# A change to a kernel

A Trainium2 kernel in raw Bass. Each change is traced through the code before it is run; then its result is given, and at the end why.

## The inputs

From the reference program:

~~~python
kernel_name = 'mk_dlrm_tower_d1_rec_r8_039e06'
~~~

The reference program's inputs, by name, type and shape:

~~~text
dense_ctx: float32 [512, 16]
ids: int32 [512, 32]
tbl_0: float32 [125000, 64]
tbl_1: float32 [1000, 64]
tbl_2: float32 [1250, 64]
tbl_3: float32 [125000, 64]
tbl_4: float32 [12500, 64]
tbl_5: float32 [1000, 64]
tbl_6: float32 [1000, 64]
tbl_7: float32 [1250, 64]
tbl_8: float32 [12500, 64]
tbl_9: float32 [1250, 64]
tbl_10: float32 [1250, 64]
tbl_11: float32 [125000, 64]
tbl_12: float32 [1250, 64]
tbl_13: float32 [1250, 64]
tbl_14: float32 [1000, 64]
tbl_15: float32 [1250, 64]
tbl_16: float32 [12500, 64]
tbl_17: float32 [1000, 64]
tbl_18: float32 [1000, 64]
tbl_19: float32 [1250, 64]
tbl_20: float32 [1000, 64]
tbl_21: float32 [12500, 64]
tbl_22: float32 [1250, 64]
tbl_23: float32 [12500, 64]
tbl_24: float32 [12500, 64]
tbl_25: float32 [1250, 64]
tbl_26: float32 [1250, 64]
tbl_27: float32 [1000, 64]
tbl_28: float32 [12500, 64]
tbl_29: float32 [1250, 64]
tbl_30: float32 [1250, 64]
tbl_31: float32 [1000, 64]
W_top1: float32 [272, 512]
b_top1: float32 [512]
W_top2: float32 [512, 256]
b_top2: float32 [256]
W_top3: float32 [256, 1]
L0_rec_W0: float32 [128, 1024]
L0_rec_b0: float32 [128]
L0_rec_W1: float32 [128, 4096]
L0_rec_b1: float32 [128]
~~~

## The kernel

This version passes the check below.

~~~python
from contextlib import ExitStack
import numpy as np
import concourse.bass as bass
from concourse import mybir
B, F, DE, H = 512, 32, 64, 128
P = 128
NC = B // P
HF = F // 2
NS = HF // 2
NX = HF * HF
NBK = 2 * NS
BW = HF + 4
NP = NBK * BW
NQ = 4
CW = NP // NQ
TB = HF + 1
NT = NBK // NQ * TB
NN = NT + 1
BP = P // 2
KB = 4
NK = BP // KB
NJ = NK // 2
KP = 2 * KB
XW = HF + NS
PPS = 2
F1, F2 = 512, 256
DC = 16
NG = 4
NDT = (NN + 3) // 4
VORDER = [*[("cross", m) for m in range(HF, F)], *[("near", m) for m in range(HF)],
          *[("near", m) for m in range(HF, F)], *[("cross", m) for m in range(HF)]]
V_BY_DVE = (24, 26, 28, 30, 48, 50, 52, 54)
X_BEHIND_V = {25: 0, 48: 1, 63: 2}
DORDER = (*range(9, 17), *range(9), 17)
D_BY_DVE = (9, 11, 13, 15, 17)
WARM = 10
XPAIR = {1: 0, 3: 1, 5: 2}
TILES = {1: (5, 4, 4, 4, 4, 4), 2: (5, 5, 5, 5, 5, 5), 3: (5, 5, 5, 5, 5, 5)}
AHEAD, BEHIND = (40, 35, 35), 12
XFIELDS = F // NG
LAYER = {6: "h1", 7: "h2"}
def bank_uses():
    uses = [(("x", 0, g), 4 + g % 2) for g in range(NG)]
    later = []
    for c in range(NC):
        for j in range(NJ):
            if c and j in LAYER:
                later.append((LAYER[j], c - 1, 0))
            if c < NC - 1 and j in XPAIR:
                later.append(("x", c + 1, XPAIR[j]))
        if c:
            later.append(("y", c - 1, 0))
        if c < NC - 1:
            later.append(("x", c + 1, NG - 1))
    return uses + [(use, 4 + i % 2) for i, use in enumerate(later)]
def build(nc, ids, tables, near_a, near_b, cross_a, cross_b, w1t, w0z, b0, b1, ctxt, wt1, bt1, wt2, bt2, wt3, out):
    f32, i32 = mybir.dt.float32, mybir.dt.int32
    ALU, ACT = mybir.AluOpType, mybir.ActivationFunctionType
    with ExitStack() as ctx:
        def sb(name, shape, dt=f32):
            return ctx.enter_context(nc.sbuf_tensor(name, shape, dt))
        def sem(name):
            return ctx.enter_context(nc.semaphore(name))
        xt_n, u_n = BP * 2 * XW, CW * P
        U_AT = 2 * xt_n
        D_AT = U_AT + u_n
        MAIN_N = U_AT + 2 * u_n
        main = sb("main", [P, MAIN_N])
        XT = main[:, 0:U_AT].rearrange("p (c b m) -> p c b m", c=2, m=2 * XW)
        U = main[:, U_AT:MAIN_N].rearrange("p (c n h b) -> p c n h b", c=2, h=2, b=BP)
        W1T = main[:, U_AT:U_AT + F * H].rearrange("p (m o) -> p m o", m=F)
        near_at = U_AT + F * H
        NEAR, NEAR_B = [main[:, near_at + i * NQ * NN:near_at + (i + 1) * NQ * NN].rearrange("p (q n) -> p q n", q=NQ)
                        for i in range(2)]
        cross_at = near_at + 2 * NQ * NN
        CROSS, CROSS_B = [main[:, cross_at + i * NX:cross_at + (i + 1) * NX] for i in range(2)]
        assert cross_at + 2 * NX <= D_AT and NN <= CW
        D = main[:, D_AT:D_AT + NN * P].rearrange("p (n q m) -> p n q m", q=NQ, m=F)
        coef = sb("coef", [P, NN * H])
        DT = coef[:, :].rearrange("p (n o) -> p n o", o=H)
        FX = coef[:, 0:F * NX].rearrange("p (m n) -> p m n", m=F)
        def in_main(at, dims):
            return bass.AP(main[:, 0:1].tensor, at, [[MAIN_N, P]] + dims)
        def in_fx(at, dims):
            return bass.AP(coef[:, 0:1].tensor, at, [[NN * H, P]] + dims)
        PP = sb("PP", [P, PPS, KP, NP])
        W0Z = sb("W0Z", [P, 8, H])
        ZT = sb("ZT", [P, 2, P])
        XG = sb("XG", [P, F, DE])
        WT1, WT1C, WT2 = sb("WT1", [P, 2, F1]), sb("WT1C", [P, F1]), sb("WT2", [P, 4, F2])
        H1, H2, Y = sb("H1", [P, 4, P]), sb("H2", [P, 2, P]), sb("Y", [1, B])
        CTX = sb("CTX", [P, B])
        ident = sb("ident", [P, P])
        idx = sb("idx", [P, NC, F], i32)
        b0s, b1s = sb("b0s", [P, 1]), sb("b1s", [P, 1])
        b64 = sb("b64", [P, 2])
        bt1s, bt2s, wt3s = sb("bt1s", [P, 4]), sb("bt2s", [P, 2]), sb("wt3s", [P, 2])
        psum = ctx.enter_context(nc.psum_tensor("psum", [P, 8, 512], f32))
        bank = [psum[:, i, :] for i in range(8)]
        XP = bank[7][:, 0:KP * F].rearrange("p (b m) -> p b m", m=F)
        def in_xp(at, dims):
            return bass.AP(psum[:, 0, 0:1].tensor, 7 * 512 + at, [[8 * 512, P]] + dims)
        ids_in, cross_in, near_in, small_in = sem("ids_in"), sem("cross_in"), sem("near_in"), sem("small_in")
        w1_in = [sem(f"w1_in{i}") for i in range(8)]
        w0z_in, mlp_in = sem("w0z_in"), sem("mlp_in")
        id_zero, id_done = sem("id_zero"), sem("id_done")
        gathered = [sem(f"gathered{i}") for i in range(NG)]
        zeroed, padded = sem("zeroed"), sem("padded")
        cross_sum, near_sum, b_sum = sem("cross_sum"), sem("near_sum"), sem("b_sum")
        v_mm, v_act, v_dve = sem("v_mm"), sem("v_act"), sem("v_dve")
        moved = sem("moved")
        dt_mm, dt_act, dt_dve = sem("dt_mm"), sem("dt_act"), sem("dt_dve")
        pair_act = sem("pair_act")
        x_mm, x_act, x_dve = sem("x_mm"), sem("x_act"), sem("x_dve")
        xt_full = sem("xt_full")
        pp_ready, e_ready, xp_ready = sem("pp_ready"), sem("e_ready"), sem("xp_ready")
        t_mm, u_ev = sem("t_mm"), sem("u_ev")
        z_mm, z_ev = sem("z_mm"), sem("z_ev")
        h1_mm, h1_ev, h2_mm, h2_ev = sem("h1_mm"), sem("h1_ev"), sem("h2_mm"), sem("h2_ev")
        y_mm, y_ev, out_done = sem("y_mm"), sem("y_ev"), sem("out_done")
        pair_uses = bank_uses()
        pair_bank, pair_out, pair_before, last_use, layers_out = {}, {}, {}, {}, 0
        for use, to in pair_uses:
            pair_bank[use] = to
            if use[0] == "x":
                _, c, g = use
                pair_out[use] = [(x_act, NG * c + g + 1)]
                if c or g == NG - 1:
                    pair_out[use].append((x_dve, NG * (c - 1) + g + 2))
            else:
                layers_out += 1
                pair_out[use] = [(pair_act, layers_out)]
            if to in last_use:
                pair_before[use] = last_use[to]
            last_use[to] = use
        def x_out(engine, copy, c, g, p):
            engine.wait_ge(x_mm, NG * c + g + 1)
            src = bank[pair_bank["x", c, g]][BP * p:BP * p + BP, :].rearrange("d (i b) -> d b i", i=4)
            at = NS + XFIELDS * g + p
            for h in range(2):
                rows = slice(BP * h, BP * h + BP)
                last = copy(XT[rows, c % 2, :, at:at + XFIELDS - 1:2], src[:, rows, :])
            return last
        def wait_v(engine, n):
            dve_has = len([i for i in V_BY_DVE if i < n])
            engine.wait_ge(v_act, n - dve_has)
            if dve_has:
                engine.wait_ge(v_dve, dve_has)
        def wait_out(engine, use):
            for done, count in pair_out[use]:
                engine.wait_ge(done, count)
        def v_out(copy, n):
            what, m = VORDER[n]
            src = bank[n % 4]
            if what == "near":
                return copy(D[:, :, :, m].rearrange("p n q -> p q n"),
                            src[:, 0:NQ * NN].rearrange("p (q n) -> p q n", q=NQ))
            if m < HF:
                return copy(FX[:, m, :], src[:, 0:NX])
            return copy(FX[:, m, :].rearrange("p (j a) -> p a j", a=HF), src[:, 0:NX].rearrange("p (a j) -> p a j", a=HF))
        def coefficient_slot(n):
            return coef[:, 4 * n * H:min(4 * n + 4, NN) * H]
        block = ctx.enter_context(nc.Block())
        @block.sync
        def _(sp):
            sp.dma_start(idx[:, :, :], ids).then_inc(ids_in, 16)
            sp.dma_start(CROSS, cross_a).then_inc(cross_in, 16)
            sp.dma_start(CROSS_B, cross_b).then_inc(cross_in, 16)
            for i in (4, 5, 6, 7, 0, 1, 2, 3):
                sp.dma_start(W1T[:, 4 * i:4 * i + 4, :], w1t[:, 4 * i:4 * i + 4, :]).then_inc(w1_in[i], 16)
            sp.dma_start(W0Z[:, :, :], w0z).then_inc(w0z_in, 16)
            sp.dma_start(WT1[:, :, :], wt1[0:2 * P, :].rearrange("(k p) n -> p k n", p=P)).then_inc(mlp_in, 16)
            sp.wait_ge(padded, 2)
            sp.dma_start(WT1C[0:DC, :], wt1[2 * P:, :]).then_inc(mlp_in, 16)
            sp.dma_start(WT2[:, :, :], wt2.rearrange("(k p) n -> p k n", p=P)).then_inc(mlp_in, 16)
            sp.wait_ge(y_ev, 1)
            sp.dma_start(out.rearrange("b o -> o b"), Y[:, :]).then_inc(out_done, 16)
            sp.wait_ge(out_done, 16)
        @block.gpsimd
        def _(pool):
            pool.memset(ident[:, :], 0.0).then_inc(id_zero, 1)
            pool.wait_ge(id_zero, 1)
            pool.affine_select(out=ident[:, :], in_=ident[:, :], compare_op=ALU.not_equal, fill=1.0, base=0,
                               pattern=[[-1, P]], channel_multiplier=1).then_inc(id_done, 1)
            pool.wait_ge(ids_in, 16)
            for c in range(NC):
                for f in range(F):
                    g = f // XFIELDS
                    if c and f % XFIELDS == 0:
                        pool.wait_ge(gathered[g], 16 * XFIELDS * c)
                        pool.wait_ge(x_mm, NG * (c - 1) + g + 1)
                    pool.indirect_dma_start(
                        out=XG[:, f, :], out_offset=None, in_=tables[f],
                        in_offset=bass.IndirectOffsetOnAxis(ap=idx[:, c, f:f + 1], axis=0),
                    ).then_inc(gathered[g], 16)
        @block.vector
        def _(dve):
            v = nc.vector
            v.memset(CTX[:, :], 0.0).then_inc(padded, 1)
            v.memset(WT1C[:, :], 0.0).then_inc(padded, 1)
            dve.wait_ge(cross_in, 32)
            v.tensor_tensor(CROSS, CROSS, CROSS_B, ALU.add).then_inc(cross_sum, 1)
            ends = PP[:, :, :, :].rearrange("p s b (n w) -> p (s b) n w", w=BW)
            v.memset(ends[:, :, 0:1, BW - 1], 1.0).then_inc(zeroed, 1)
            v.memset(ends[:, :, 1:NBK, BW - 1], 0.0).then_inc(zeroed, 1)
            v.memset(NEAR[:, 1:NQ, NT:NN], 0.0).then_inc(zeroed, 1)
            dve.wait_ge(near_in, 48)
            other, other_b = [t[:, 0, 0:NT].rearrange("p (g n) -> p g n", g=2)[:, :, HF:] for t in (NEAR, NEAR_B)]
            v.tensor_tensor(other, other, other_b, ALU.add).then_inc(near_sum, 1)
            v.tensor_tensor(NEAR[:, 1:, 0:NT], NEAR[:, 1:, 0:NT], NEAR_B[:, 1:, 0:NT], ALU.add).then_inc(near_sum, 1)
            dve.wait_ge(small_in, 96)
            v.tensor_scalar_mul(b64[:, 0:1], b0s[:, :], float(DE)).then_inc(b_sum, 1)
            v.tensor_scalar_mul(b64[:, 1:2], b1s[:, :], float(DE)).then_inc(b_sum, 1)
            def move(half, second, f0, f1):
                m0, base = (0, HF * NX) if half else (HF, 0)
                turn = 1 if half else -1
                for s in range(1 if second else 0, NS):
                    start = f0 - turn * s if second else f0
                    wrap = (-turn * s) % HF
                    cuts = {start % HF, (start + f1 - f0 - 1) % HF + 1, wrap, 0, HF}
                    cuts = sorted(cuts)
                    for j0, j1 in zip(cuts, cuts[1:]):
                        field = (j0 + turn * s) % HF if second else j0
                        if not f0 <= field < f1:
                            continue
                        q, n = s // 2, (2 * half + s % 2) * TB + j0
                        d = in_main(D_AT + n * P + q * F + m0, [[P, j1 - j0], [1, HF]])
                        other = (j0 + turn * s) % HF
                        off = base + (other * NX + j0 * HF if second else j0 * NX + other * HF)
                        last = v.tensor_tensor(d, d, in_fx(off, [[NX + HF, j1 - j0], [1, HF]]), ALU.add)
                if f0 <= (NS if second else 0) < f1:
                    d = in_main(D_AT + (2 * half * TB + HF) * P + m0, [[F, NQ], [TB * P, 2], [1, HF]])
                    off = base + (NS * NX if second else NS * HF)
                    last = v.tensor_tensor(d, d, in_fx(off, [[2 * (NX + HF), NQ], [NX + HF, 2], [1, HF]]), ALU.add)
                last.then_inc(moved, 1)
            def coefficients_out(i):
                dve.wait_ge(dt_mm, i + 1)
                slot = coefficient_slot(DORDER[i])
                v.tensor_copy(slot, bank[i % 4][:, 0:slot.shape[1]]).then_inc(dt_dve, 1)
            def v_copies(n0, n1):
                for n in V_BY_DVE:
                    if n0 <= n < n1:
                        dve.wait_ge(v_mm, n + 1)
                        v_out(v.tensor_copy, n).then_inc(v_dve, 1)
            v_copies(0, F)
            wait_v(dve, F)
            move(1, False, 0, HF)
            dve.wait_ge(moved, 1)
            move(1, True, 0, HF)
            v_copies(F, 2 * F)
            wait_v(dve, 2 * F - NS)
            move(0, False, 0, NS)
            dve.wait_ge(moved, 3)
            move(0, True, 0, NS)
            wait_v(dve, 2 * F)
            dve.wait_ge(moved, 4)
            move(0, False, NS, HF)
            dve.wait_ge(moved, 5)
            move(0, True, NS, HF)
            for i in D_BY_DVE:
                coefficients_out(i)
            def repeat(c, b0, b1):
                if b0 == 0:
                    wait_out(dve, ("x", c, NG - 1))
                at = (c % 2) * xt_n + b0 * 2 * XW
                v.tensor_copy(in_main(at, [[2 * XW, b1 - b0], [NS + F, 2], [1, NS]]),
                              in_main(at + HF, [[2 * XW, b1 - b0], [NS, 2], [1, NS]])).then_inc(xt_full, 1)
                dve.wait_ge(xt_full, 2 * c + (1 if b0 == 0 else 2))
            def products(c, j):
                n = NJ * c + j
                if n >= PPS:
                    dve.wait_ge(t_mm, 2 * (n - PPS + 1))
                dve.wait_ge(xp_ready, n + 1)
                pp = PP[:, n % PPS].rearrange("p b (s w) -> p b s w", w=BW)
                parts = 1 if j else 2
                nb = KP // parts
                for i in range(parts):
                    lo = nb * i
                    x0 = (c % 2) * xt_n + (KP * j + lo) * 2 * XW + NS
                    for g in range(2):
                        at = x0 + g * HF
                        v.tensor_tensor(pp[:, lo:lo + nb, g * NS:(g + 1) * NS, 0:HF],
                                        in_xp(lo * F + g * HF, [[F, nb], [0, NS], [1, HF]]),
                                        in_main(at, [[2 * XW, nb], [2 * g - 1, NS], [1, HF]]), ALU.mult)
                    x = XT[:, c % 2, KP * j + lo:KP * j + lo + nb, NS:NS + F].rearrange("p b (g m) -> p b g m", g=2)
                    v.tensor_tensor(pp[:, lo:lo + nb, :, HF].rearrange("p b (g m) -> p b g m", g=2),
                                    XP[:, lo:lo + nb, :].rearrange("p b (g m) -> p b g m", g=2)[:, :, :, 0:NS],
                                    x[:, :, :, NS:HF], ALU.mult).then_inc(pp_ready, 2 // parts)
            for c in range(NC):
                x_out(dve, v.tensor_copy, c, NG - 1, 1).then_inc(x_dve, 1)
                repeat(c, 0, KP)
                for j in range(NJ):
                    products(c, j)
                    if j == 0:
                        repeat(c, KP, BP)
                    if c < NC - 1 and j - 2 in XPAIR:
                        x_out(dve, v.tensor_copy, c + 1, XPAIR[j - 2], 1).then_inc(x_dve, 1)
            for k in (1, 3):
                dve.wait_ge(h1_mm, 4 * (NC - 1) + k + 1)
                v.tensor_scalar(H1[:, k, :], bank[k][:, 0:P], bt1s[:, k:k + 1], 0.0, ALU.add, ALU.max).then_inc(h1_ev, 1)
            dve.wait_ge(h2_mm, 2 * NC)
            v.tensor_scalar(H2[:, 1, :], bank[5][:, 0:P], bt2s[:, 1:2], 0.0, ALU.add, ALU.max).then_inc(h2_ev, 1)
        @block.scalar
        def _(act):
            a = nc.scalar
            def copy(dst, src):
                return a.activation(dst, src, ACT.Copy)
            for dst, src in ((NEAR[:, :, 0:NT], near_a), (NEAR_B[:, :, 0:NT], near_b), (NEAR[:, 0, NT:NN], b0)):
                act.dma_start(dst, src).then_inc(near_in, 16)
            for dst, src in ((b0s[:, :], b0), (b1s[:, :], b1), (bt1s[:, :], bt1), (bt2s[:, :], bt2), (wt3s[:, :], wt3)):
                act.dma_start(dst, src).then_inc(small_in, 16)
            act.wait_ge(padded, 2)
            act.dma_start(CTX[0:DC, :], ctxt).then_inc(small_in, 16)
            for n in range(2 * F):
                if n not in V_BY_DVE:
                    act.wait_ge(v_mm, n + 1)
                    v_out(copy, n).then_inc(v_act, 1)
                if n in X_BEHIND_V:
                    x_out(act, copy, 0, X_BEHIND_V[n], 0)
                    x_out(act, copy, 0, X_BEHIND_V[n], 1).then_inc(x_act, 1)
            for i, n in enumerate(DORDER):
                if i not in D_BY_DVE:
                    act.wait_ge(dt_mm, i + 1)
                    slot = coefficient_slot(n)
                    copy(slot, bank[i % 4][:, 0:slot.shape[1]]).then_inc(dt_act, 1)
            def x_copy(n):
                c, j = divmod(n, NJ)
                wait_out(act, ("x", c, NG - 1))
                act.wait_ge(x_mm, NG * (c + 1))
                if n:
                    act.wait_ge(pp_ready, 2 * n)
                copy(XP, XT[:, c % 2, KP * j:KP * j + KP, NS:NS + F]).then_inc(xp_ready, 1)
            def e_columns(n):
                c, j = divmod(n, NJ)
                wait_out(act, ("x", c, NG - 1))
                if n >= PPS:
                    act.wait_ge(t_mm, 2 * (n - PPS + 1))
                copy(PP[:, n % PPS].rearrange("p b (s w) -> p b s w", w=BW)[:, :, :, HF + 1:HF + 3],
                     XT[:, c % 2, KP * j:KP * j + KP, NS:NS + F].rearrange("p b (s w) -> p b s w", w=2)).then_inc(e_ready, 1)
            x_out(act, copy, 0, NG - 1, 0).then_inc(x_act, 1)
            x_copy(0)
            e_columns(0)
            e_columns(1)
            x_copy(1)
            act.wait_ge(b_sum, 2)
            def moments_out(c, k):
                n = NK * c + k
                act.wait_ge(t_mm, n + 1)
                if c == 1 and k == 0:
                    act.wait_ge(dt_mm, NDT)
                if c >= 2 and k == 0:
                    act.wait_ge(z_mm, c - 1)
                copy(U[:, c % 2, :, :, KB * k:KB * k + KB].rearrange("p n h i -> p h n i"),
                     psum[:, 2 * (n % 2):2 * (n % 2) + 2, 0:KB * CW].rearrange("p h (i n) -> p h n i", i=KB)).then_inc(u_ev, 1)
            def z_out(c):
                act.wait_ge(z_mm, c + 1)
                a.activation(ZT[:, 1, :], bank[6][:, 0:P], ACT.Identity, bias=b64[:, 1:2]).then_inc(z_ev, 1)
                a.activation(ZT[:, 0, :], bank[6][:, P:2 * P], ACT.Identity, bias=b64[:, 0:1]).then_inc(z_ev, 1)
            def layer_out(c, layer):
                src = bank[pair_bank[layer, c, 0]]
                if layer == "h1":
                    act.wait_ge(h1_mm, 4 * (c + 1))
                    for k in range(4):
                        last = a.activation(H1[:, k, :], src[:, k * P:k * P + P], ACT.Relu, bias=bt1s[:, k:k + 1])
                elif layer == "h2":
                    act.wait_ge(h2_mm, 2 * (c + 1))
                    for n in range(2):
                        last = a.activation(H2[:, n, :], src[:, n * P:n * P + P], ACT.Relu, bias=bt2s[:, n:n + 1])
                else:
                    act.wait_ge(y_mm, c + 1)
                    last = copy(Y[:, P * c:P * c + P], src[0:1, 0:P])
                last.then_inc(pair_act, 1)
            for c in range(NC):
                for j in range(NJ):
                    moments_out(c, 2 * j)
                    moments_out(c, 2 * j + 1)
                    if j < NJ - 2:
                        x_copy(NJ * c + j + 2)
                        e_columns(NJ * c + j + 2)
                    if c and j in LAYER:
                        layer_out(c - 1, LAYER[j])
                    if c and j == 5:
                        z_out(c - 1)
                    if c < NC - 1 and j in XPAIR:
                        x_out(act, copy, c + 1, XPAIR[j], 0).then_inc(x_act, 1)
                if c:
                    layer_out(c - 1, "y")
                if c < NC - 1:
                    x_out(act, copy, c + 1, NG - 1, 0).then_inc(x_act, 1)
                    x_copy(NJ * (c + 1))
                    e_columns(NJ * (c + 1))
                    e_columns(NJ * (c + 1) + 1)
                    x_copy(NJ * (c + 1) + 1)
            z_out(NC - 1)
            for k in (0, 2):
                act.wait_ge(h1_mm, 4 * (NC - 1) + k + 1)
                a.activation(H1[:, k, :], bank[k][:, 0:P], ACT.Relu, bias=bt1s[:, k:k + 1]).then_inc(h1_ev, 1)
            act.wait_ge(h2_mm, 2 * (NC - 1) + 1)
            a.activation(H2[:, 0, :], bank[4][:, 0:P], ACT.Relu, bias=bt2s[:, 0:1]).then_inc(h2_ev, 1)
            act.wait_ge(y_mm, NC)
            copy(Y[:, B - P:B], bank[6][0:1, 0:P]).then_inc(y_ev, 1)
        @block.tensor
        def _(pe):
            mm, transpose = nc.tensor.matmul, nc.tensor.transpose
            pe.wait_ge(id_done, 1)
            for _ in range(WARM):
                mm(bank[7][:, 0:P], ident[:, :], ident[:, :], start=True, stop=True)
            def x_group(c, g):
                pe.wait_ge(gathered[g], 16 * XFIELDS * (c + 1))
                if (use := ("x", c, g)) in pair_before:
                    wait_out(pe, pair_before[use])
                for i in range(4):
                    f = XFIELDS * g + 2 * i
                    last = transpose(bank[pair_bank[use]][:, i * P:(i + 1) * P],
                                     XG[:, f:f + 2, :].rearrange("p f d -> p (f d)"), ident[:, :])
                last.then_inc(x_mm, 1)
            for n, (what, m) in enumerate(VORDER):
                if n == 0:
                    pe.wait_ge(cross_sum, 1)
                if n == HF:
                    pe.wait_ge(near_sum, 2)
                    pe.wait_ge(zeroed, 3)
                if n < F and m % 4 == 0:
                    pe.wait_ge(w1_in[m // 4], 16)
                if n >= 4:
                    wait_v(pe, n - 3)
                pairs = CROSS if what == "cross" else NEAR.rearrange("p q n -> p (q n)")
                mm(bank[n % 4][:, 0:pairs.shape[1]], W1T[:, m, :], pairs, start=True, stop=True).then_inc(v_mm, 1)
                if n in X_BEHIND_V:
                    x_group(0, X_BEHIND_V[n])
            def wait_coefficients(i):
                dve_has = len([k for k in D_BY_DVE if k < i])
                pe.wait_ge(dt_act, i - dve_has)
                if dve_has:
                    pe.wait_ge(dt_dve, dve_has)
            for i, n in enumerate(DORDER):
                if i == 0:
                    wait_v(pe, 2 * F)
                    pe.wait_ge(moved, 2)
                if n == 0:
                    pe.wait_ge(moved, 6)
                if i >= 4:
                    wait_coefficients(i - 3)
                for k in range(min(4, NN - 4 * n)):
                    last = transpose(bank[i % 4][:, k * P:(k + 1) * P], D[:, 4 * n + k].rearrange("p q m -> p (q m)"), ident[:, :])
                last.then_inc(dt_mm, 1)
            x_group(0, NG - 1)
            def moments(c, k):
                n = NK * c + k
                pe.wait_ge(pp_ready, n + 1)
                if k % 2 == 0:
                    pe.wait_ge(e_ready, n // 2 + 1)
                if n == 0:
                    wait_coefficients(NDT)
                if n >= 2:
                    pe.wait_ge(u_ev, n - 1)
                for i in range(KB):
                    for q in range(NQ):
                        for h in range(2):
                            lo = BP * h
                            pp = PP[lo:lo + BP, n // 2 % PPS, k % 2 * KB + i, :].rearrange("p (g w) -> p g w", g=2)
                            last = mm(bank[2 * (n % 2) + h][F * q:F * q + F, i * CW:i * CW + CW],
                                      XT[lo:lo + BP, c % 2, KB * k + i, NS:NS + F],
                                      pp[:, :, q * 2 * BW:(q + 1) * 2 * BW], start=True, stop=True)
                last.then_inc(t_mm, 1)
            def contract(c):
                if c:
                    pe.wait_ge(z_ev, 2 * c)
                z1, z0 = bank[6][:, 0:P], bank[6][:, P:2 * P]
                pe.wait_ge(u_ev, NK * (c + 1))
                if c == 0:
                    pe.wait_ge(w0z_in, 16)
                for n in range(8):
                    mm(z0, W0Z[:, n, :], U[:, c % 2, n // 2 * BW + TB + n % 2].rearrange("p h b -> p (h b)"),
                       start=n == 0, stop=n == 7)
                    yield
                for n in range(NN):
                    at = n // TB * BW + n % TB if n < NT else BW - 1
                    last = mm(z1, DT[:, n, :], U[:, c % 2, at].rearrange("p h b -> p (h b)"), start=n == 0, stop=n == NN - 1)
                    if n == NN - 1:
                        last.then_inc(z_mm, 1)
                    yield
            def context(c, k, to):
                mm(to, WT1C[:, k * P:k * P + P], CTX[:, P * c:P * c + P], start=True, stop=False)
            def layer_1(k, to):
                cols = slice(k * P, (k + 1) * P)
                mm(to, WT1[:, 0, cols], ZT[:, 0, :], start=False, stop=False)
                mm(to, WT1[:, 1, cols], ZT[:, 1, :], start=False, stop=True).then_inc(h1_mm, 1)
            def layer_2(n, to):
                for k in range(4):
                    last = mm(to, WT2[:, k, n * P:(n + 1) * P], H1[:, k, :], start=k == 0, stop=k == 3)
                last.then_inc(h2_mm, 1)
            def layer_3(to):
                for k in range(2):
                    last = mm(to, wt3s[:, k:k + 1], H2[:, k, :], start=k == 0, stop=k == 1)
                last.then_inc(y_mm, 1)
            def layers(c, layer):
                to = bank[pair_bank[layer, c, 0]]
                wait_out(pe, pair_before[layer, c, 0])
                if layer == "h1":
                    pe.wait_ge(z_ev, 2 * (c + 1))
                    pe.wait_ge(mlp_in, 48)
                    for k in range(4):
                        context(c, k, to[:, k * P:k * P + P])
                        layer_1(k, to[:, k * P:k * P + P])
                elif layer == "h2":
                    wait_out(pe, ("h1", c, 0))
                    for n in range(2):
                        layer_2(n, to[:, n * P:n * P + P])
                else:
                    wait_out(pe, ("h2", c, 0))
                    layer_3(to[0:1, 0:P])
            tiles = iter(())
            for c in range(NC):
                for j in range(NJ):
                    moments(c, 2 * j)
                    moments(c, 2 * j + 1)
                    for _ in range(TILES[c][j] if c and j < len(TILES[c]) else 0):
                        next(tiles)
                    if c and j in LAYER:
                        layers(c - 1, LAYER[j])
                    if c < NC - 1 and j in XPAIR:
                        x_group(c + 1, XPAIR[j])
                tiles = contract(c)
                if c < NC - 1:
                    for _ in range(AHEAD[c]):
                        next(tiles)
                if c:
                    layers(c - 1, "y")
                if c < NC - 1:
                    x_group(c + 1, NG - 1)
                    for _ in range(BEHIND):
                        next(tiles)
            for _ in tiles:
                pass
            pe.wait_ge(u_ev, NK * NC)
            for k in range(4):
                context(NC - 1, k, bank[k][:, 0:P])
            pe.wait_ge(z_ev, 2 * NC)
            for k in range(4):
                layer_1(k, bank[k][:, 0:P])
            pe.wait_ge(h1_ev, 4)
            for n in range(2):
                layer_2(n, bank[4 + n][:, 0:P])
            pe.wait_ge(h2_ev, 2)
            layer_3(bank[6][0:1, 0:P])
def kernel(**inputs):
    import concourse.bacc as bacc
    from concourse.bass_utils import run_bass_kernel_spmd
    a = {n: np.asarray(x) for n, x in inputs.items()}
    w0 = a["L0_rec_W0"].reshape(H, F, F)
    i, j = [], []
    for q in range(NQ):
        for block in range(4):
            g, s = block // 2, 2 * q + block % 2
            for n, shift in [(n, s) for n in range(HF)] + [(s, NS)]:
                i.append(HF * g + n)
                j.append(HF * g + (n + (shift if g else -shift)) % HF)
    arrays = {
        "ids": a["ids"].reshape(NC, P, F).transpose(1, 0, 2),
        **{f"tbl_{f}": a[f"tbl_{f}"] for f in range(F)},
        "near_a": w0[:, i, j].reshape(H, NQ, NT), "near_b": w0[:, j, i].reshape(H, NQ, NT),
        "cross_a": w0[:, :HF, HF:].reshape(H, NX), "cross_b": w0[:, HF:, :HF].transpose(0, 2, 1).reshape(H, NX),
        "w1t": a["L0_rec_W1"].reshape(H, F, H).transpose(2, 1, 0),
        "w0z": w0.reshape(H, F, 2, 4, 4).transpose(3, 1, 2, 4, 0).reshape(P, 8, H),
        "b0": a["L0_rec_b0"].reshape(H, 1), "b1": a["L0_rec_b1"].reshape(H, 1),
        "ctxt": a["dense_ctx"].T, "wt1": a["W_top1"], "bt1": a["b_top1"].reshape(4, P).T,
        "wt2": a["W_top2"], "bt2": a["b_top2"].reshape(2, P).T, "wt3": a["W_top3"].reshape(2, P).T,
    }
    arrays = {n: np.ascontiguousarray(x) for n, x in arrays.items()}
    nc = bacc.Bacc("TRN2", target_bir_lowering=False, num_devices=1)
    d = {n: nc.dram_tensor(f"in_{n}", x.shape, mybir.dt.from_np(x.dtype), kind="ExternalInput").ap()
         for n, x in arrays.items()}
    out = nc.dram_tensor("out", (B, 1), mybir.dt.float32, kind="ExternalOutput").ap()
    build(nc, d["ids"], [d[f"tbl_{f}"] for f in range(F)], d["near_a"], d["near_b"], d["cross_a"], d["cross_b"],
          d["w1t"], d["w0z"], d["b0"], d["b1"], d["ctxt"], d["wt1"], d["bt1"], d["wt2"], d["bt2"], d["wt3"], out)
    r = run_bass_kernel_spmd(nc, [{f"in_{n}": x for n, x in arrays.items()}], core_ids=[0])
    return r.results[0]["out"]
~~~

## The check

Each version is built for the chip and then run in the instruction-level simulator with its race detector on. The run must end, and the outputs must be finite and agree with the reference within bounds. A version can fail by a data race, a semaphore race, a deadlock, NaN or inf, wrong values, a read of memory that it has not written, or a refusal by the build. The simulator fills memory that was never written with NaN and refuses most reads of bytes that still belong to an earlier tile.

## Change 1, to the kernel above

~~~diff
--- before.py
+++ after.py
@@ -35,8 +35,8 @@
 D_BY_DVE = (9, 11, 13, 15, 17)
 WARM = 10
 XPAIR = {1: 0, 3: 1, 5: 2}
-TILES = {1: (5, 4, 4, 4, 4, 4), 2: (5, 5, 5, 5, 5, 5), 3: (5, 5, 5, 5, 5, 5)}
-AHEAD, BEHIND = (40, 35, 35), 12
+TILES = {1: (7, 6, 6, 6, 6, 6), 2: (7, 7, 7, 7, 7, 6), 3: (7, 7, 7, 7, 7, 6)}
+AHEAD, BEHIND = (28, 24, 24), 12
 XFIELDS = F // NG
 LAYER = {6: "h1", 7: "h2"}
 def bank_uses():
~~~

### Trace

1. The diff has one hunk of two lines.
 - `TILES`: row 1 becomes (7, 6, 6, 6, 6, 6), and rows 2 and 3 become (7, 7, 7, 7, 7, 6). It sets how many `next(tiles)` calls follow each moments pair on the tensor queue.
 - `AHEAD`: (40, 35, 35) becomes (28, 24, 24). `BEHIND` stays at 12.
 - Touched: the positions of the `contract` matmuls, which write bank 6, read `U`, `DT` and `W0Z`, and increment `z_mm`. No shape, buffer or wait count is edited.

2. How many yields does `contract(c)` have? HF = 16, NS = 8, NBK = 16 and TB = 17, so NT = 16/4·17 = 68 and NN = 69. The generator yields 8 + 69 = 77 times.
 - Contract(0): 28 + 12 + (7 + 5·6 = 37) = 77.
 - Contract(1): 24 + 12 + (5·7 + 6 = 41) = 77.
 - Contract(2): 24 + 12 + 41 = 77.
 - Contract(3) is drained by `for _ in tiles`.

 The 77th `next` stops at the last `yield`, after `last.then_inc(z_mm, 1)`. No bare `next` raises StopIteration, and no tile is dropped when `tiles = contract(c)` replaces the iterator.

3. Could a tuple index fail? `TILES[c][j] if c and j < len(TILES[c]) else 0`: each row has six entries, so j = 0..5 take tiles and j = 6, 7 take none. `AHEAD[c]` is read for c = 0..2 only and has three entries.

4. Does the last tile still come before its consumer? In chunk c the 77th tile issues at j = 5, after `moments(c, 11)`. Scalar runs `z_out(c - 1)` at j == 5, after `moments_out(c, 11)`, waiting on `z_mm` ≥ c. The tensor queue reaches that increment without needing anything later from scalar, because tiles after the first contain no wait. For c = 1, scalar waits for `z_mm` 1; `moments(1, 11)` needs `u_ev` ≥ 26, already given by earlier moments_out calls. There is no cycle. `layers(c - 1, "h1")` at j = 6 waits on `z_ev` 2c, which z_out supplies.

5. Does the generator's opening wait move? `pe.wait_ge(z_ev, 2 * c)`, `pe.wait_ge(u_ev, NK * (c + 1))` and `w0z_in` run at the first `next`, which is in the AHEAD loop before and after, since 28 and 24 exceed zero. For c = 1, z_ev ≥ 2 came from `z_out(0)` at j = 5 of chunk 1; u_ev ≥ 32 needs moments 31, issued already. These close.

6. More tiles now run while scalar writes the next `U`. Is a half overwritten under a reader? Contract(0) reads `U[:, 0]` through j = 5 of chunk 1, while chunk 1's `moments_out` writes `U[:, 1]`. Chunk 2 writes half 0 again, with `if c >= 2 and k == 0: act.wait_ge(z_mm, c - 1)`: z_mm ≥ 1 is contract(0)'s last matmul. Chunk 3 asks z_mm ≥ 2, contract(1)'s last. Both hold however the 77 are spread. `U` half 1 over `D` is guarded by `dt_mm` ≥ NDT at c == 1.

7. Is bank 6 safe with the longer spread? z0 (columns 128–255) takes the first 8 tiles, for chunks 0–2 all inside AHEAD (28 or 24), and is complete before z1's `start=n == 0`. The Trainium skill's PSUM page says a first-matmul flag clears bits over the whole bank and not data, so z0's finished sums stay. Between z1's tiles the queue issues moments to banks 0–3, and x_group and layers to banks 4–5 through `pair_bank`. Scalar reads bank 6 only after `z_mm` (or `y_mm` at the end). The z1 accumulation therefore meets no foreign clear and no collision.

8. Do other guards depend on tile placement? `x_group(c + 1, ...)` waits `gathered` and `pair_before`; `moments` waits `pp_ready`, `e_ready` and `u_ev`. None counts tiles. `XT` and `PP` reuse is gated by `x_mm` and `t_mm`, whose order against the moments is unchanged; matmuls start and complete in program order per the skill's TensorE page. `DT` is written before `wait_coefficients(NDT)` in the first moments and not afterwards.

9. Weighing: counts sum exactly, the final tile stays at j = 5, and no wait moved. The riskiest access is the longer read of `U[:, c % 2]` across the next chunk, closed by `act.wait_ge(z_mm, c - 1)`. The forecast is a pass, as only a redistribution of matmuls was made.

Verdict before the run: it passes the check (chance of passing: 96 in 100).

### Result

The version passed the check. It also gave the right result on a Trainium2 chip.

## Why change 1 passed

A near version deadlocked:

~~~text
DeadlockException: Deadlock detected!
simulate(): machine quiescent with 19 timeline(s) still parked — deadlock:
  core 0 I-1243: parked on SemWait { wait: SyncWait { sync_type: semaphore, id: 142, ant_name: Some("z_mm"), wait_mode: sem_ge_imm, wait_value: Some(1), wait_reg: None }, receive_overhead_ns: 8 }
  core 0 I-2979: parked on SemWait { wait: SyncWait { sync_type: semaphore, id: 143, ant_name: Some("z_ev"), wait_mode: sem_ge_imm, wait_value: Some(2), wait_reg: None }, receive_overhead_ns: 12 }
[cut]
~~~

From that version to this one:

~~~diff
--- before.py
+++ after.py
@@ -36,5 +36,5 @@
 WARM = 10
 XPAIR = {1: 0, 3: 1, 5: 2}
-TILES = {1: (5, 4, 4, 4, 4, 4), 2: (5, 5, 5, 5, 5, 5), 3: (5, 5, 5, 5, 5, 5)}
+TILES = {1: (7, 6, 6, 6, 6, 6), 2: (7, 7, 7, 7, 7, 6), 3: (7, 7, 7, 7, 7, 6)}
 AHEAD, BEHIND = (28, 24, 24), 12
 XFIELDS = F // NG
~~~

The version holds because each `contract(c)` still issues all its tiles before scalar needs the sum. The generator yields 8 + NN = 8 + 69 = 77 times, and only at `n == NN - 1` does it run `last.then_inc(z_mm, 1)`. The new constants give 28 + 12 + 37 = 77 for chunk 0 and 24 + 12 + 41 = 77 for chunks 1 and 2, so the increment issues at j = 5. Scalar's `z_out(c - 1)` at j = 5 waits for it, and `layers(c - 1, "h1")` at j = 6 waits for `z_ev`.

The near version kept AHEAD at (28, 24, 24) with the old `TILES`: 28 + 12 + 25 = 65 for chunk 0, 12 short. The increment sat in the 12 tiles that no `next(tiles)` draws. Scalar parked at `z_mm` ≥ 1; at j = 6 a wait for `z_ev` ≥ 2 parked too, likely the tensor queue's in `layers(0, "h1")`. Those are the two waits in the printed part of the message, which does not name the engines. The remaining tiles are in no queue at all: `tiles = contract(c)` at the end of chunk 1 drops them undrawn. The line that differs, `TILES`, restores the 12 missing tiles.

The rule comes from the code: the generator advances only when it is drawn from, by `next(tiles)` or `for _ in tiles`, so the draws ahead of the tensor queue's first wait that depends on the consumer must reach the last yield.

The trace in hindsight. The forecast was right. Step 2 decided it, with step 4: the count of 77 yields against 28 + 12 + 37 and 24 + 12 + 41, and the place of the last tile before `z_out`. Step 4 names the waits that the near version's message shows parked.

Step 4's "tiles after the first contain no wait" is true: every wait in `contract` precedes its first yield. One statement in step 5 is too wide: it puts the first `next` in the AHEAD loop, but `contract(3)` has no such loop and starts in `for _ in tiles`. The verdict does not rest on it.

No step rested on left-out lines. The simulator pass and the right result on the chip settle the doubts in steps 6 and 7 about `U` reuse and bank 6 for this run.

To carry over. When matmuls drawn from a generator are redistributed across loop trips, add up the draws before the consumer's wait and compare them with the number of yields up to the semaphore increment.
